# A change to a kernel

A Trainium2 kernel in raw Bass. Each change is traced through the code before it is run; then its result is given, and at the end why.

## The inputs

From the reference program:

~~~python
kernel_name = 'mk_xattn_ffn_d4_seqx_r8_c213b9'
~~~

The reference program's inputs, by name, type and shape:

~~~text
x: float32 [32, 64, 128]
ctx_1024: float32 [32, 64, 128]
_lenS2: int32 [32]
mask_BxS2_bk0: bool [32, 64]
L0_xattn_igate_w: float32 [4, 384]
L0_xattn_igate_b: float32 [4]
L0_xattn_fgate_w: float32 [4, 384]
L0_xattn_fgate_b: float32 [4]
L0_xattn_out_w: float32 [128]
L0_ffn_router_w: float32 [8, 128]
L0_ffn_w1: float32 [8, 256, 128]
L0_ffn_b1: float32 [8, 256]
L0_ffn_w2: float32 [8, 128, 256]
L0_ffn_b2: float32 [8, 128]
L1_xattn_Wq: float32 [128, 1024]
L1_xattn_Wk: float32 [128, 1024]
L1_xattn_Wv: float32 [128, 1024]
L1_xattn_Wo: float32 [1024, 128]
L1_xattn_q_norm_w: float32 [64]
L1_xattn_k_norm_w: float32 [64]
L1_ffn_gate_w: float32 [8, 128]
L1_ffn_up_w: float32 [8, 128, 128]
L1_ffn_up_b: float32 [8, 128]
L1_ffn_down_w: float32 [8, 128, 128]
L1_ffn_down_b: float32 [8, 128]
L1_ffn_sh_up_w: float32 [128, 128]
L1_ffn_sh_up_b: float32 [128]
L1_ffn_sh_down_w: float32 [128, 128]
L1_ffn_sh_down_b: float32 [128]
L2_xattn_sa_wq: float32 [128, 1024]
L2_xattn_sa_wk: float32 [128, 1024]
L2_xattn_sa_wv: float32 [128, 1024]
L2_xattn_sa_wo: float32 [1024, 128]
L2_xattn_sa_bo: float32 [128]
L2_xattn_ca_wq: float32 [128, 1024]
L2_xattn_ca_wk: float32 [128, 1024]
L2_xattn_ca_wv: float32 [128, 1024]
L2_xattn_ca_wo: float32 [1024, 128]
L2_xattn_ca_bo: float32 [128]
L2_xattn_ln1_g: float32 [128]
L2_xattn_ln1_b: float32 [128]
L2_xattn_ln2_g: float32 [128]
L2_xattn_ln2_b: float32 [128]
L2_xattn_ln3_g: float32 [128]
L2_xattn_ln3_b: float32 [128]
L2_xattn_fc1_w: float32 [128, 512]
L2_xattn_fc1_b: float32 [512]
L2_xattn_fc2_w: float32 [512, 128]
L2_xattn_fc2_b: float32 [128]
L2_ffn_ternary_weight: int32 [128, 128]
L2_ffn_bias: float32 [128]
L2_ffn_act_scale: float32 []
L3_xattn_Wq: float32 [128, 128]
L3_xattn_bq: float32 [128]
L3_xattn_Wk: float32 [128, 128]
L3_xattn_bk: float32 [128]
L3_xattn_Wv: float32 [128, 128]
L3_xattn_bv: float32 [128]
L3_xattn_Wo: float32 [128, 128]
L3_xattn_bo: float32 [128]
L3_ffn_W_in: float32 [128, 512]
L3_ffn_b_in: float32 [512]
L3_ffn_W_out: float32 [512, 128]
L3_ffn_b_out: float32 [128]
~~~

## The kernel

This version passes the check below. Parts that the changes do not touch are left out, as marked.

~~~python
from contextlib import ExitStack
import concourse.bass as bass
from concourse import mybir
F32 = mybir.dt.float32
I32 = mybir.dt.int32
U32 = mybir.dt.uint32
U8 = mybir.dt.uint8
ALU = mybir.AluOpType
ACT = mybir.ActivationFunctionType
AX = mybir.AxisListType.X
ABSMAX = bass.bass_isa.ReduceOp.absmax
P = 128
B, S, D = 32, 64, 128
T = B * S
TILES = T // P
PAIRS = TILES // 2
PT = 2 * P
# ... lines 18 to 20 left out
BUMP = 64
# ... lines 22 to 32 left out
WIDTH = sum(n for _, n in SECTIONS)
ROWS = ["out_w", "sa_bo", "ca_bo", "ln1_g", "ln1_b", "ln2_g", "ln2_b", "ln3_g", "ln3_b", "fc2_b",
        "tern_b", "l3_bo", "l3_bout"]
class Stage:
    def __init__(self, index, units, before, sems, reps=PAIRS, ring=6):
# ... lines 38 to 40 left out
        self.filled0, self.base = (before.filled0 + len(before.units) * before.reps, {
            e: before.base[e] + before.per[e] * before.reps for e in "av"}) if before else (0, {"a": BUMP, "v": BUMP})
        self.per = {e: sum(1 for _, k in units if k == e) for e in "av"}
        self.ring = ring
    def bank(self, name):
        return self.names.index(name) % self.ring
    def filled(self, p, name):
        return p * len(self.units) + (self.filled0 + self.names.index(name) + 1)
# ... lines 49 to 52 left out
    def emptied(self, p, name):
        return self._emptied(p, self.names.index(name), 0)
    def emptied_before(self, p, name):
        return self._emptied(p, self.names.index(name), 1)
    def bank_free(self, p, name):
        j = self.names.index(name)
        if j >= self.ring:
            return self._emptied(p, j - self.ring, 0)
        last = max(k for k in range(len(self.units)) if k % self.ring == j % self.ring)
        return self._emptied(p, last, 1)
def build_program(nc, wpack, x_in, ctx_in, ctxT_in, rows_in, moeb_in, lens_in, mask_in, tern_in, scale_in, out,
                  layers=8):
    es = ExitStack()
    with es:
# ... lines 67 to 70 left out
        W = sb("weights", [P, WIDTH])
        wcol, at = {}, 0
# ... lines 73 to 75 left out
        def w(name):
            a, n = wcol[name]
            return W[:, a:a + n]
        x_all = sb("x_all", [P, TILES, D])
        xT_all = sb("xT_all", [P, T])
        ctxT_all = sb("ctxT_all", [P, T])
        tok_all = sb("tok_all", [P, TILES, D])
# ... lines 83 to 85 left out
        moeb = sb("moeb", [9, 2, D])
        ternw = sb("ternw", [P, D])
        ident = sb("ident", [P, P])
        xs = sb("xs", [P, PT])
        cs = sb("cs", [P, PT])
        xn = sb("xn", [P, 2, D])
# ... lines 92 to 97 left out
        euler = sb("euler", [P, 16])
        work = sb("work", [P, 12288])
        small = sb("small", [P, 512])
        iota8 = sb("iota8", [P, 16])
        ix = sb("ix", [P, 2, 8], U32)
# ... lines 103 to 118 left out
        def bank(i):
            return big[:, i, :]
        ybank = bank(6)[:, 0:PT].rearrange("p (u d) -> p u d", u=2)
# ... lines 122 to 125 left out
        def row(name, n=2):
            i = ROWS.index(name)
            return rows[:, i:i + 1, :].to_broadcast([P, n, D])
        def pair(ap3, p):
            return ap3[:, bass.ds(2 * p, 2), :]
        def cols(ap2, p):
            return ap2[:, bass.ds(PT * p, PT)]
        weights_in = [sem(f"weights_in{i}") for i in range(5)]
# ... lines 134 to 138 left out
        banks_filled = sem("banks_filled")
        act_emptied = sem("act_emptied")
        dve_emptied = sem("dve_emptied")
        y_filled = sem("y_filled")
        xn_ready = sem("xn_ready")
        xt_filled = sem("xt_filled")
        xt_stored = sem("xt_stored")
        staged = sem("staged")
        inputs_used = sem("inputs_used")
# ... lines 148 to 152 left out
        sems = {"a": act_emptied, "v": dve_emptied}
        stages = []
        def stage(units, reps=PAIRS):
            s = Stage(len(stages), units, stages[-1] if stages else None, sems, reps)
            stages.append(s)
            return s
        def pipelined(these, mixing, inputs, late, tail=[]):
# ... lines 160 to 169 left out
        lstm.pro = stage([("gates", "a")], 1)
        lstm.body = stage(lstm_units, PAIRS - 1)
        lstm.epi = stage([u for u in lstm_units if u[0] != "gates"], 1)
        def moe_units(nu, nd, lag):
            u = [("route", "v"), ("up0", "a"), ("up1", "a")]
            ups, downs = list(range(2, nu)), list(range(nd))
            per = nu / nd
            done = 2
            for d in downs:
                need = min(nu, int(per * (d + 1) + 0.99) + lag)
                while done < need:
                    u.append((f"up{done}", "a"))
                    done += 1
                if d == nd - 1:
                    u.append(("combT", "v"))
                u.append((f"down{d}", "v"))
            return u
        moe0 = stage(moe_units(8, 4, 2))
        scores4 = [(f"s{u}{half}", "v") for u in range(2) for half in range(2)]
        mixing8 = [(f"{k}{u}{n}", "a") for k in "po" for u in range(2) for n in range(2)]
# ... lines 190 to 196 stand in the diff
        tern = stage([])
        att3 = stage([])
        att3.pro = stage([("qk", "a")], 1)
        att3.one = stage(scores4 + [("qk", "a"), ("p00", "a"), ("p01", "a"), ("v", "v"), ("p10", "a"), ("p11", "a")], 1)
        att3.body = stage(scores4 + [("o", "v"), ("qk", "a"), ("p00", "a"), ("p01", "a"), ("oT", "a"), ("v", "v"),
                                   ("p10", "a"), ("p11", "a")], PAIRS - 2)
        att3.epi = stage(scores4 + [("o", "v"), ("p00", "a"), ("p01", "a"), ("oT", "a"), ("v", "v"), ("p10", "a"),
                                    ("p11", "a"), ("o_last", "v"), ("oT_last", "a")], 1)
        hid3 = stage([("up0", "a"), ("up1", "a")])
        out3 = stage([])
        plan = {0: [], 1: [lstm], 2: [moe0], 3: [att1], 4: [moe1], 5: [satt, catt, ffn2], 6: [tern], 7: [att3],
                8: [hid3, out3]}
        run = [s for k in range(layers + 1) for s in plan[k]]
        weight_group = {lstm: 0, moe0: 1, att1: 2, moe1: 3}
        class Handoff:
            def __init__(self, name, n):
                self.sem, self.n = sem(name), n
            def at(self, p, k):
                return self.sem, p * self.n + k
# ... lines 216 to 218 left out
        def norm_stats(v, src, held=main):
            st, mv, var, _ = held
            for u in range(2):
                v.bn_stats(st[:, u, :], src[:, u, :])
            v.drain()
            for u in range(2):
                v.bn_aggr(mv[:, u, :], st[:, u, :])
            v.drain()
            v.tensor_scalar(var, mv[:, :, 1], 1e-5, None, ALU.add).then_inc(var_ready, 1)
        def norm_apply(v, src, dst, value, held=main):
            _, mv, _, rstd = held
            v.wait_ge(rstd_ready, value)
            for u in range(2):
                ins = v.tensor_scalar(dst[:, u, :], src[:, u, :], mv[:, u, 0:1], rstd[:, u:u + 1],
                                      ALU.subtract, ALU.mult)
            return ins
# ... lines 235 to 242 left out
        def root(s, p, k):
            return p * roots[s][1] + (roots[s][0] + k)
        def take_root(g, s, p, k):
            g.wait_ge(var_ready, root(s, p, k))
            _, _, var, rstd = inner if s is ffn2 and k == 1 else main
            g.tensor_tensor(rstd, var, nhalf[:, 0:2], ALU.pow).then_inc(rstd_ready, 1)
        def store_normed(v, s, p):
            pass
        def turn_normed(pe, g):
            pe.wait_ge(xn_ready, g)
            pe.wait_ge(xt_stored, g)
            for u in range(2):
                ins = pe.transpose(xtbank[:, u * P:(u + 1) * P], xn[:, u, :], ident[:])
            ins.then_inc(xt_filled, 1)
        settled = sem("settled")
        def settle(pe):
            pe.sem_inc(settled, 1)
        def store_turned(act, g, p):
            act.wait_ge(xt_filled, g + BUMP)
            act.activation(cols(xT_all, p), xtbank, ACT.Copy).then_inc(xt_stored, 1)
        def g_of(s, p):
            return p + PAIRS * stages_run.index(s)
# ... lines 265 to 273 left out
        def first_vector(v):
# ... lines 275 to 281 left out
            v.tensor_scalar(var16, mv16[:, :, 1], 1e-5, None, ALU.add).then_inc(var_ready, 1)
            v.wait_ge(weights_in[0], 16)
            gw = w("gates").rearrange("p (g k n) -> p g k n", g=2, k=3)
            v.tensor_tensor(gw[:, :, 1, :], gw[:, :, 1, :], gw[:, :, 2, :], ALU.add).then_inc(gates_merged, 1)
            v.wait_ge(rstd_ready, 1)
            for p in range(PAIRS):
                if p:
                    v.wait_ge(xt_filled, p + BUMP)
# ... lines 290 to 293 left out
                ins.then_inc(xn_ready, 1)
# ... lines 295 to 319 left out
        def steps_lstm(eng, part):
            s = lstm
            for ring, this, nxt in ((s.pro, False, True), (s.body, True, True), (s.epi, True, False)):
                if eng is nc.tensor:
                    eng.wait_ge(act_emptied, ring.base["a"])
                    eng.wait_ge(dve_emptied, ring.base["v"])
# ... lines 326 to 331 left out
        def lstm_tensor(pe):
            s = lstm
            gw = w("gates").rearrange("p (k n) -> p k n", k=6)
            def part(ring, i, p, this, nxt, last=True):
                if nxt:
# ... lines 337 to 339 left out
                    bk = bank(ring.bank("gates"))
# ... lines 341 to 373 left out
                if this:
# ... lines 375 to 378 left out
                    bk = bank(ring.bank("num"))
# ... lines 380 to 392 left out
        def lstm_scalar(act):
            s = lstm
            def part(ring, i, p, this, nxt, last=True):
                if nxt:
                    act.wait_ge(banks_filled, ring.filled(i, "gates"))
                    bk = bank(ring.bank("gates"))
                    act.activation(lstm_ig, bk[:, 0:PT], ACT.Identity, bias=w("gate_bias")[:, 0:1])
                    act.activation(lstm_z, bk[:, PT:2 * PT], ACT.Identity,
                                   bias=w("gate_bias")[:, 1:2]).then_inc(act_emptied, 1)
                if this and last:
                    store_turned(act, g_of(s, p - 1), before(act, p - 1 if isinstance(p, int) else p + (PAIRS - 1)))
                if this:
# ... lines 405 to 407 left out
                    act.activation(lstm_em.rearrange("p (u h) -> p u h", u=2), m8[:, :, :, 0], ACT.Exp,
                                   scale=-1.0).then_inc(act_emptied, 1)
                    act.activation(lstm_D, lstm_D, ACT.Exp).then_inc(h_lstm["D"].sem, 1)
# ... lines 411 to 419 left out
                if nxt:
# ... lines 421 to 424 left out
                    for h in range(2):
                        ins = act.activation(lstm_R[:, h, :], lstm_G, ACT.Identity, scale=negrow2[:, h:h + 1],
                                             bias=row1h[:, h:h + 1])
# ... lines 428 to 433 left out
        def lstm_vector(v):
# ... lines 435 to 489 left out
            def scaled(p):
# ... lines 491 to 499 left out
            def ending(p):
                v.wait_ge(xt_filled, g_of(s, p) + BUMP)
                norm_apply(v, xr, xn, root(s, p, 1)).then_inc(xn_ready, 1)
            def part(ring, i, p, this, nxt, last=True):
                v.drain()
                if this:
                    exponent(ring, i)
                if nxt:
                    magnitude(ring, i, p + 1)
                if this:
                    decayed(ring, i, p)
                if this and last:
                    scaled(p - 1)
                if nxt:
                    scans(p + 1)
                if this:
                    if last:
                        ending(p - 1)
                    divided(ring, i, p)
# ... lines 519 to 521 left out
        lg = small[:, 0:16].rearrange("p (u e) -> p u e", u=2)
        mx8 = small[:, 16:32].rearrange("p (u e) -> p u e", u=2)
        ds8 = small[:, 32:48].rearrange("p (u e) -> p u e", u=2)
        es8 = small[:, 48:64].rearrange("p (u e) -> p u e", u=2)
        idxf = small[:, 64:68].rearrange("p (u e) -> p u e", u=2)
        tsum = small[:, 68:70]
        wtop = small[:, 70:74].rearrange("p (u e) -> p u e", u=2)
        comb = small[:, 80:98].rearrange("p (u e) -> p u e", u=2)
        comb2 = small[:, 100:116].rearrange("p (u e) -> p u e", u=2)
        combT = small[:, 128:384]
        hT = work[:, 0:4096].rearrange("p (c t) -> p c t", t=PT)
        prod = work[:, 4096:4096 + 2304]
        def moe(tag, s, pre, experts, chunks, func, layer):
# ... lines 535 to 539 left out
            asked = Handoff(f"{tag}_exp_asked", 1)
            given = Handoff(f"{tag}_exp_given", 1)
            comb_ready = Handoff(f"{tag}_comb_ready", 1)
            upw = w(pre + "_up").rearrange("p (c f) -> p c f", f=P)
            dnw = w(pre + "_down").rearrange("p (c f) -> p c f", f=D)
            def tensor(pe):
                pe.wait_ge(weights_in[weight_group[s]], 16)
                with pe.Fori(0, PAIRS) as p:
                    g = g_of(s, p)
                    pe.wait_ge(staged, g + 1 - PAIRS)
                    for n, name in enumerate(s.names):
# ... lines 551 to 553 left out
                        bk = bank(s.bank(name))
# ... lines 555 to 566 left out
                        else:
# ... lines 568 to 570 left out
                            pe.wait_ge(*s.emptied(p, f"up{last // 2}"))
# ... lines 572 to 579 left out
                        if name == ups[-1]:
                            pe.drain().then_inc(inputs_used, 1)
                        if name == downs[-2]:
                            turn_normed(pe, g)
                    pe.wait_ge(*s.emptied(p, "combT"))
# ... lines 585 to 587 left out
                    ins.then_inc(y_filled, 1)
            def scalar(act):
                act.preload_act_table(func)
                with act.Fori(0, PAIRS) as p:
                    for name in ups:
                        j = int(name[2:])
                        act.wait_ge(banks_filled, s.filled(p, name))
                        for c in range(2 * j, min(2 * j + 2, nch)):
                            ins = act.activation(hT[:, c, :], bank(s.bank(name))[:, (c % 2) * PT:(c % 2 + 1) * PT],
                                                 func, bias=w(pre + "_upb")[:, c:c + 1])
                        ins.then_inc(act_emptied, 1)
                    store_turned(act, g_of(s, p), before(act, p))
            def vector(v):
                def sort(p):
                    v.wait_ge(banks_filled, s.filled(p, "route"))
                    v.tensor_copy(lg, bank(s.bank("route"))[:, 0:16].rearrange("p (u e) -> p u e", u=2)) \
                        .then_inc(dve_emptied, 1)
                    v.drain()
                    for u in range(2):
                        v.max(mx8[:, u, :], lg[:, u, :])
                    v.drain()
                    v.tensor_tensor(ds8, mx8, mx8[:, :, 0:1].to_broadcast([P, 2, 8]), ALU.subtract) \
                        .then_inc(asked.sem, 1)
                    for u in range(2):
                        v.max_index(ix[:, u, :], mx8[:, u, :], lg[:, u, :])
                    v.drain()
                    v.tensor_copy(idxf, ix[:, :, 0:2])
                def weigh(p):
                    v.wait_ge(*given.at(p, 1))
# ... lines 617 to 641 left out
                    v.tensor_tensor(comb[:, :, 0:8], comb[:, :, 0:8], comb2, ALU.add).then_inc(comb_ready.sem, 1)
                def combine(p):
                    v.drain()
                    for name in s.names[1:]:
                        if name.startswith("up"):
                            continue
                        v.wait_ge(banks_filled, s.filled(p, name))
                        if name == "combT":
                            v.tensor_copy(combT[0:experts, :], bank(s.bank(name))[0:experts, 0:PT]) \
                                .then_inc(dve_emptied, 1)
# ... lines 652 to 654 left out
                        bk = bank(s.bank(name)).rearrange("p (u e d) -> p u e d", u=2, e=2)
# ... lines 656 to 658 left out
                        ins.then_inc(dve_emptied, 1)
                    v.drain()
                def add_up(p):
# ... lines 662 to 666 left out
                    v.wait_ge(y_filled, p + yb(s))
# ... lines 668 to 671 left out
                def ending(p):
                    v.wait_ge(xt_filled, g_of(s, p) + BUMP)
                    ins = norm_apply(v, xr, xn, root(s, p, 1))
                    if layer == 1:
                        v.drain()
                        ins = v.tensor_tensor(pair(tok_all, p), xn[:], row("sa_bo"), ALU.add)
                    ins.then_inc(xn_ready, 1)
                def step(p, last=True):
                    v.drain()
                    sort(p)
                    if last:
                        add_up(p - 1)
                    weigh(p)
                    if last:
                        ending(p - 1)
                    combine(p)
                if experts == 9:
                    v.memset(comb[:, :, 8:9], 1.0)
                step(0, last=False)
                with v.Fori(1, PAIRS) as p:
# ... lines 692 to 697 stand in the diff
            return tensor, scalar, vector, pool
        ystages = [s for s in run if s is not lstm and s is not hid3]
        def yb(s):
            return ystages.index(s) * PAIRS + 1
        qT = work[:, 0:2048].rearrange("p (c t) -> p c t", t=PT)
        kT = work[:, 2048:4096].rearrange("p (c t) -> p c t", t=PT)
        vv = work[:, 4096:6144].rearrange("p (u n) -> p u n", u=2)
        sm = work[:, 6144:8192].rearrange("p (u n) -> p u n", u=2)
        pT = work[:, 8192:10240].rearrange("p (u c t) -> p u c t", u=2, c=8)
        oT = work[:, 10240:12288].rearrange("p (u c t) -> p u c t", u=2, c=8)
        mxs = small[:, 0:32].rearrange("p (u g) -> p u g", u=2)
        rs = small[:, 32:64].rearrange("p (u g) -> p u g", u=2)
        ssq = small[:, 64:128]
        rsq = small[:, 128:192]
        def soft_in(v, s, i, p, u, neg, h):
            every = sm[:, u, :].rearrange("p (g k) -> p g k", k=S)
            if neg is not None:
                for half in range(2):
                    v.wait_ge(banks_filled, s.filled(i, f"s{u}{half}"))
                    v.tensor_tensor(sm[:, u, 512 * half:512 * half + 512].rearrange("p (c k) -> p c k", k=P),
                                    bank(s.bank(f"s{u}{half}")).rearrange("p (c k) -> p c k", k=P),
                                    cols(neg, p)[:, None, u * P:(u + 1) * P].to_broadcast([P, 4, P]), ALU.add) \
                        .then_inc(dve_emptied, 1)
# ... lines 721 to 726 left out
            for half in range(2):
                v.wait_ge(banks_filled, s.filled(i, f"s{u}{half}"))
# ... lines 729 to 731 left out
            for half in range(2):
                v.tensor_tensor(every[:, 8 * half:8 * half + 8, :],
                                bank(s.bank(f"s{u}{half}")).rearrange("p (g k) -> p g k", k=S),
                                mxs[:, u, 8 * half:8 * half + 8, None].to_broadcast([P, 8, S]), ALU.subtract) \
                    .then_inc(dve_emptied, 1)
            v.drain().then_inc(h["arg"].sem, 1)
        def soft_exp(act, p, u, scale, h):
            act.wait_ge(*h["arg"].at(p, u + 1))
            act.activation(sm[:, u, :], sm[:, u, :], ACT.Exp, scale=scale).then_inc(h["exp"].sem, 1)
        def soft_out(v, p, u, h):
            every = sm[:, u, :].rearrange("p (g k) -> p g k", k=S)
            v.wait_ge(*h["exp"].at(p, u + 1))
# ... lines 744 to 749 left out
        def probs_turned(pe, s, i, p, u, ready):
            pe.wait_ge(*ready.at(p, u + 1))
            for half in range(2):
                name = f"p{u}{half}"
                pe.wait_ge(*s.bank_free(i, name))
# ... lines 755 to 758 left out
        def store_probs(act, s, i, u):
            for half in range(2):
                act.wait_ge(banks_filled, s.filled(i, f"p{u}{half}"))
                act.activation(pT[:, u, 4 * half:4 * half + 4, :].rearrange("p c t -> p (c t)"),
                               bank(s.bank(f"p{u}{half}")), ACT.Copy).then_inc(act_emptied, 1)
        def steps(eng, s, part):
            for ring, this, nxt in ((s.pro, False, True), (s.body, True, True), (s.epi, True, False)):
                if eng is nc.tensor:
                    eng.wait_ge(act_emptied, ring.base["a"])
                    eng.wait_ge(dve_emptied, ring.base["v"])
# ... lines 769 to 774 left out
        def attention(tag, s, wq, wk, wv, wo, normed, group, neg, end):
# ... lines 776 to 782 left out
            scale = 64.0 ** -0.5
# ... lines 784 to 789 left out
            def scores(pe, s, i, u):
                for half in range(2):
                    pe.wait_ge(*s.bank_free(i, f"s{u}{half}"))
                    settle(pe)
                for hp in range(8):
                    half, c = hp % 2, hp // 2
                    bk = bank(s.bank(f"s{u}{half}"))
# ... lines 797 to 804 left out
            def project(pe, s, i):
                if normed:
                    for u in range(2):
                        for c in range(4):
                            src, wt = (xs, wq) if c < 2 else (cs, wk)
                            pe.wait_ge(*s.bank_free(i, f"tok{u}{c}"))
# ... lines 811 to 814 left out
                for c in range(8):
                    wt, src = (wq, xs) if c < 4 else (wk, vsrc)
                    pe.wait_ge(*s.bank_free(i, f"qk{c}"))
# ... lines 818 to 821 left out
            def values(pe, s, i):
                for c in range(4):
                    u, n = c // 2, c % 2
                    pe.wait_ge(*s.bank_free(i, f"v{c}"))
# ... lines 826 to 839 left out
            def mix(pe, s, i, u):
# ... lines 841 to 845 left out
                for hp in range(8):
                    half, place = hp % 2, 4 * (hp % 2) + hp // 2
                    for b in range(2):
                        bk = bank(s.bank(f"o{u}{b}"))
# ... lines 850 to 856 left out
            def tensor(pe):
# ... lines 858 to 865 left out
                def part(ring, i, p, this, nxt, last=True):
# ... lines 867 to 896 left out
            def scalar(act):
                def part(ring, i, p, this, nxt, last=True):
# ... lines 899 to 931 left out
                            act.activation(rsq, rsq, ACT.Exp, scale=-0.5).then_inc(h["root"].sem, 1)
# ... lines 933 to 976 left out
                        ins.then_inc(h["scaled"].sem, 1)
# ... lines 978 to 1017 left out
        def end_residual(bias=None):
# ... lines 1019 to 1046 left out
        def ffn_tensor(pe):
            s = ffn2
            pe.wait_ge(xn_ready, g_of(s, 0))
            def up(p):
# ... lines 1051 to 1053 left out
            def down(p):
                pe.wait_ge(*s.emptied(p, "up1"))
                pe.wait_ge(*y_read.at(p, 1))
                down_product(pe, w("fc2"), hT)
# ... lines 1058 to 1072 left out
        def down_product(pe, weights, hidden, y=None):
# ... lines 1074 to 1080 left out
        def ffn_scalar(act):
            s = ffn2
            def hidden(p):
# ... lines 1084 to 1216 left out
        def att3_tensor(pe):
# ... lines 1218 to 1243 left out
            def part(ring, i, p, turn):
# ... lines 1245 to 1266 left out
                if ring is not s.epi:
# ... lines 1268 to 1270 left out
                    bk = bank(ring.bank("qk"))
# ... lines 1272 to 1302 left out
        def att3_scalar(act):
# ... lines 1304 to 1308 left out
            def queries(ring, i):
                act.wait_ge(banks_filled, ring.filled(i, "qk"))
                bk = bank(ring.bank("qk"))
# ... lines 1312 to 1314 left out
            def part(ring, i, p, turn):
                if ring is s.pro:
                    queries(ring, i)
                    return
                if turn == 1:
                    store_turned(act, g_of(s, p), before(act, p))
                soft_exp(act, p, 0, 8.0 ** -0.5, h3)
                if ring is not s.epi:
                    queries(ring, i)
                soft_exp(act, p, 1, 8.0 ** -0.5, h3)
                for half in range(2):
                    act.wait_ge(banks_filled, ring.filled(i, f"p0{half}"))
                    act.activation(pT[:, 0, 4 * half:4 * half + 4, :].rearrange("p c t -> p (c t)"),
                                   bank(ring.bank(f"p0{half}")), ACT.Copy).then_inc(act_emptied, 1)
                if turn == 2:
                    store_turned(act, g_of(s, p) - 1, p - 2)
                if ring is not s.one:
                    heads_turned(ring, i, "oT")
                for half in range(2):
                    act.wait_ge(banks_filled, ring.filled(i, f"p1{half}"))
                    act.activation(pT[:, 1, 4 * half:4 * half + 4, :].rearrange("p c t -> p (c t)"),
                                   bank(ring.bank(f"p1{half}")), ACT.Copy).then_inc(act_emptied, 1)
                if ring is s.epi:
                    store_turned(act, g_of(s, p), p - 1)
                    heads_turned(ring, i, "oT_last")
# ... lines 1340 to 1349 left out
        def att3_vector(v):
# ... lines 1351 to 1359 left out
            def part(ring, i, p, turn):
                if ring is s.pro:
                    v.tensor_copy(vx[:, :, 16:18], parity[:, None, :].to_broadcast([P, 32, 2]))
                    return
                v.drain()
                soft_in(v, ring, i, p, 0, None, h3)
                if turn == 2:
                    end3[1](v, s, p - 2)
                soft_in(v, ring, i, p, 1, None, h3)
                if ring is not s.one:
                    divided(ring, i, "o")
                v.wait_ge(banks_filled, ring.filled(i, "v"))
                v.tensor_tensor(vx[:, :, 0:16].rearrange("p g (a e) -> p g a e", a=2),
                                bank(ring.bank("v")).rearrange("p (g a e) -> p g a e", a=2, e=8),
                                parity[:, None, :, None].to_broadcast([P, 32, 2, 8]), ALU.mult) \
                    .then_inc(dve_emptied, 1)
                v.drain().then_inc(h3["values"].sem, 1)
                if ring is not s.one:
                    end3[0](v, s, p - 1)
                if ring is s.epi:
                    end3[1](v, s, p - 1)
                    divided(ring, i, "o_last")
                    end3[0](v, s, p)
                    end3[1](v, s, p)
# ... lines 1384 to 1404 left out
        def hid3_scalar(act):
# ... lines 1406 to 1408 left out
            with act.Fori(0, PAIRS // 4) as quad:
                for k in range(4):
                    p = quad * 4 + k
                    for j in range(2):
                        act.wait_ge(banks_filled, s.filled(p, f"up{j}"))
# ... lines 1414 to 1417 left out
                        ins.then_inc(act_emptied, 1)
# ... lines 1419 to 1426 left out
        def quantise_weights(v):
            v.wait_ge(weights_in[4], 16)
# ... lines 1429 to 1451 left out
        def columns_max(g):
            g.wait_ge(weights_in[4], 16)
            g.partition_all_reduce(wsc[:, 0:512], w("l3_in"), P, ABSMAX).then_inc(amax_given, 1)
        def hid3_vector(v):
# ... lines 1456 to 1462 left out
            v.tensor_reduce(amax[:, 0:1], amax[:, 4:6], AX, ALU.max).then_inc(amax_asked, 1)
# ... lines 1464 to 1470 left out
            with v.Fori(0, PAIRS) as p:
                v.wait_ge(*s.emptied(p, "up1"))
# ... lines 1473 to 1475 left out
            v.tensor_reduce(amax[:, 0:1], small[:, 0:PAIRS], AX, ALU.max).then_inc(amax_asked, 1)
# ... lines 1477 to 1485 left out
        def out3_scalar(act):
            act.wait_ge(hq_scale_known, 1)
            with act.Fori(0, PAIRS // 4) as quad:
                for k in range(4):
                    units = hid[:, :, bass.ds(PT * (quad * 4 + k), PT)]
                    act.activation(units, units, ACT.Copy, scale=amax[:, 2:3]).then_inc(hq_scaled.sem, 1)
        def out3_tensor(pe):
            with pe.Fori(0, PAIRS // 2) as j:
                for k in range(2):
                    pe.wait_ge(*hq_ready.at(2 * j + k, 1))
                    down_product(pe, w("l3_out"), hqs[k], (ybank, xtbank.rearrange("p (u d) -> p u d", u=2))[k])
        def out3_vector(v):
            s = out3
            def rounding(p, k):
                v.wait_ge(*hq_scaled.at(p, 1))
# ... lines 1501 to 1503 left out
            def output(p, k):
                v.wait_ge(y_filled, p + yb(s))
# ... lines 1506 to 1513 left out
                    output(2 * j + k, k)
                    rounding(2 * j + (2 + k), k)
            for k in range(2):
                output(PAIRS - 2 + k, k)
        prog = {}
        if lstm in run:
            for k, n in (("rows", 1), ("operands", 1), ("scans", 1), ("abs", 1), ("ln", 1), ("D", 1), ("hvar", 1), ("hroot", 1)):
                h_lstm[k] = Handoff("lstm_" + k, n)
            def lstm_pool(g, p):
                g.wait_ge(*h_lstm["hvar"].at(p, 1))
                g.tensor_tensor(lstm_hq, lstm_hs, nhalf[:, 0:8], ALU.pow).then_inc(h_lstm["hroot"].sem, 1)
            prog[lstm] = (lstm_tensor, lstm_scalar, lstm_vector, lstm_pool)
        if moe0 in run:
            prog[moe0] = moe("m0", moe0, "m0", 8, 2, ACT.Gelu, 0)
# ... lines 1528 to 1534 stand in the diff
            prog[catt] = attention("ca", catt, "ca_wq", "ca_wk", "ca_wv", "ca_wo", False, 4, neg_mask,
                                   end_decoder("ln2_g", "ln2_b", "fc2_b"))
            prog[ffn2] = (ffn_tensor, ffn_scalar, ffn_vector, None)
        if tern in run:
            prog[tern] = (tern_tensor, tern_scalar, tern_vector, None)
        if att3 in run:
            prog[att3] = (att3_tensor, att3_scalar, att3_vector, None)
        if hid3 in run:
            prog[hid3] = (hid3_tensor, hid3_scalar, hid3_vector, None)
            prog[out3] = (out3_tensor, out3_scalar, out3_vector, None)
        def stage_inputs(g, s, p):
            k = g_of(s, p)
            g.wait_ge(xt_stored, k + 2 - PAIRS)
            g.wait_ge(inputs_used, k + 1 - PAIRS)
            if s not in (att3, lstm):
                g.tensor_copy(xs[:], cols(xT_all, p))
            if s in (lstm, att1, catt, att3):
                g.tensor_copy(cs[:], cols(ctxT_all, p))
            if s is lstm:
                g.tensor_tensor(lstm_q, cols(xT_all, p)[:, None, :].to_broadcast([P, 4, PT]),
                                quarter[:, :, None].to_broadcast([P, 4, PT]), ALU.mult)
            g.drain().then_inc(staged, 1)
# ... lines 1557 to 1567 left out
        def take_last(g, pending):
            s, early = pending
            if early:
                early(g, PAIRS - 1)
            for k in range(roots[s][1] if s is not first else 0):
                take_root(g, s, PAIRS - 1, k + 1)
        block = es.enter_context(nc.Block())
        @block.sync
        def _(sp):
            sp.dma_start(x_all[:], x_in.rearrange("(t p) d -> p t d", p=P)).then_inc(x_in_done, 16)
            bounds = ["gates", "m0_router", "a1_wq", "m1_router", "sa_wq", None]
            for i in range(5):
                a = wcol[bounds[i]][0]
                z = wcol[bounds[i + 1]][0] if bounds[i + 1] else WIDTH
                if i == 1:
                    sp.dma_start(ctxT_all[:], ctxT_in).then_inc(ctx_in_done, 16)
                    sp.dma_start(tok_all[:], ctx_in.rearrange("(t p) d -> p t d", p=P)).then_inc(ctx_in_done, 16)
                    sp.dma_start(rows[:], rows_in.partition_broadcast(P)).then_inc(rest_in, 16)
                    sp.dma_start(moeb[:], moeb_in).then_inc(rest_in, 16)
# ... lines 1587 to 1590 left out
                sp.dma_start(W[:, a:z], wpack[:, a:z]).then_inc(weights_in[i], 16)
            if layers < 8:
                sp.wait_ge(xn_ready, PAIRS * len(stages_run))
                sp.dma_start(out.rearrange("(t p) d -> p t d", p=P), x_all[:]).then_inc(out_stored, 16)
                sp.wait_ge(out_stored, 16)
            else:
                with sp.Fori(0, PAIRS) as p:
                    sp.wait_ge(out_ready, p + 1)
                    sp.dma_start(out[bass.ds(PT * p, PT), :].rearrange("(u p) d -> p u d", p=P),
                                 pair(x_all, p)).then_inc(out_stored, 16)
                sp.wait_ge(out_stored, 16 * PAIRS)
        @block.gpsimd
        def _(g):
# ... lines 1604 to 1628 left out
            g.drain().then_inc(inputs_used, 1)
            g.wait_ge(var_ready, 1)
            g.tensor_tensor(rstd16, var16, nhalf[:, 0:TILES], ALU.pow).then_inc(rstd_ready, 1)
            g.wait_ge(ctx_in_done, 32)
            pending = (first, None)
            for s in run + [None]:
                if s in (hid3, out3):
                    if s is hid3:
                        take_last(g, pending)
                        hid3_pool(g)
                        pending = None
                    continue
                if s is None:
                    if pending:
                        take_last(g, pending)
                    continue
                if pending[1]:
                    pending[1](g, PAIRS - 1)
                if s is tern:
                    take_last(g, (pending[0], None))
                    g.drain().then_inc(staged, PAIRS)
                    with g.Fori(0, PAIRS - 1) as p:
                        take_root(g, s, p, 1)
# ... lines 1652 to 1657 stand in the diff
                if s is ffn2 and tern in run:
                    fill_tern(g)
                if s is att3:
                    att3_pool(g, s.pro, 0)
                    att3_pool(g, s.one, 0)
                    stage_inputs(g, s, 1)
                    att3_pool(g, s.body, 0)
                    stage_inputs(g, s, 2)
                    take_root(g, s, 0, 1)
                    with g.Fori(2, PAIRS - 1) as p:
                        att3_pool(g, s.body, p - 1)
                        stage_inputs(g, s, p + 1)
                        take_root(g, s, p - 1, 1)
                    take_root(g, s, PAIRS - 2, 1)
                    pending = (s, None)
                    continue
                if s in (att1, satt, catt):
                    stage_inputs(g, s, 1)
                    with g.Fori(1, PAIRS - 1) as p:
                        stage_inputs(g, s, p + 1)
                        take_root(g, s, p - 1, 1)
                    take_root(g, s, PAIRS - 2, 1)
                    pending = (s, None)
                    continue
                early = prog[s][3]
                if s is lstm:
                    stage_inputs(g, s, 1)
                    early(g, 0)
                    with g.Fori(1, PAIRS - 1) as p:
                        stage_inputs(g, s, p + 1)
                        take_root(g, s, p - 1, 1)
                        early(g, p)
                    take_root(g, s, PAIRS - 2, 1)
# ... lines 1691 to 1697 stand in the diff
                        early(g, p)
                        take_root(g, s, p - 1, 1)
                        stage_inputs(g, s, p + 1)
                    early(g, PAIRS - 1)
                    take_root(g, s, PAIRS - 2, 1)
                    pending = (s, None)
                    continue
                with g.Fori(0, PAIRS - 1) as p:
                    if early:
                        early(g, p)
                    stage_inputs(g, s, p + 1)
                    for k in range(roots[s][1]):
                        take_root(g, s, p, k + 1)
                pending = (s, early)
        @block.vector
        def _(v):
# ... lines 1714 to 1731 left out
            v.drain().then_inc(xt_filled, BUMP)
            v.drain().then_inc(y_read.sem, 1)
            v.drain().then_inc(dve_emptied, BUMP)
# ... lines 1735 to 1743 left out
        def _(act):
            act.drain().then_inc(xt_stored, 1)
            act.wait_ge(consts_made, 1)
            act.drain().then_inc(act_emptied, BUMP)
# ... lines 1748 to 1752 left out
        def _(pe):
# ... lines 1754 to 1756 left out
            for s in run:
                pe.wait_ge(act_emptied, s.base["a"])
                pe.wait_ge(dve_emptied, s.base["v"])
                prog[s][0](pe)
def pack(i):
# ... lines 1762 to 1794 left out
    moeb = np.zeros((9, 2, D), np.float32)
    moeb[0:8, 0] = a["L0_ffn_b2"]
    moeb[0:8, 1] = a["L1_ffn_down_b"]
    moeb[8, 1] = a["L1_ffn_sh_down_b"]
# ... lines 1799 to 1818 left out
~~~

## The check

Each version is built for the chip and then run in the instruction-level simulator with its race detector on. The run must end, and the outputs must be finite and agree with the reference within bounds. A version can fail by a data race, a semaphore race, a deadlock, NaN or inf, wrong values, a read of memory that it has not written, or a refusal by the build. The simulator fills memory that was never written with NaN and refuses most reads of bytes that still belong to an earlier tile.

## Change 1, to the kernel above

~~~diff
--- before.py
+++ after.py
@@ -190,7 +190,12 @@
         values4 = [(f"v{c}", "a") for c in range(4)]
         att1 = pipelined(scores4, mixing8, [(f"tok{u}{c}", "a") for u in range(2) for c in range(4)],
                          values4 + [(f"turn{u}{c}", "av"[c % 2]) for u in range(2) for c in range(4)])
-        moe1 = stage(moe_units(5, 5, 2))
+        moe1 = stage([])
+        ups5 = [(f"up{j}", "a") for j in range(5)]
+        spreads4 = [(f"b{g}", "v") for g in range(4)]
+        moe1.pro = stage([("route", "v")], 1)
+        moe1.body = stage([("combT", "a"), ("route", "v")] + ups5 + spreads4, PAIRS - 1)
+        moe1.epi = stage([("combT", "a")] + ups5 + spreads4, 1)
         satt = pipelined(scores4, mixing8, [(f"qk{c}", "a") for c in range(8)], values4)
         catt = pipelined(scores4, mixing8, [(f"qk{c}", "a") for c in range(8)], values4)
         ffn2 = stage([("up0", "a"), ("up1", "a")])
@@ -692,6 +697,213 @@
                     step(p)
                 add_up(PAIRS - 1)
                 ending(PAIRS - 1)
+            def pool(g, p):
+                g.wait_ge(*asked.at(p, 1))
+                g.tensor_tensor(es8, euler[:].rearrange("p (u e) -> p u e", u=2), ds8, ALU.pow).then_inc(given.sem, 1)
+            return tensor, scalar, vector, pool
+        def moe_shared(s):
+            asked = Handoff("m1_exp_asked", 1)
+            given = Handoff("m1_exp_given", 1)
+            comb_ready = Handoff("m1_comb_ready", 1)
+            y_taken = Handoff("m1_y_taken", 1)
+            upw = w("m1_up").rearrange("p (c f) -> p c f", f=P)
+            dnw = w("m1_down").rearrange("p (c f) -> p c f", f=D)
+            hidden = [work[:, 2304 * k:2304 * k + 2304].rearrange("p (c t) -> p c t", t=PT) for k in range(2)]
+            comb4 = small[:, 128:384].rearrange("p (u g e) -> p u g e", u=2, g=4)
+            chosen = small[:, 384:416].rearrange("p (n e) -> p n e", e=8)
+            chosen2 = small[:, 384:416].rearrange("p (u k e) -> p u k e", u=2, k=2)
+            idx4 = small[:, 64:68]
+            wtop4 = small[:, 70:74]
+            zsum = small[:, 74:76]
+            free = W[:, wcol["gates"][0]:wcol["gates"][0] + 768]
+            combT4 = [free[:, PT * k:PT * k + PT] for k in range(2)]
+            sel = free[:, 512:768].rearrange("p (i m) -> p i m", i=2)
+            def steps1(eng, part):
+                if eng is nc.tensor:
+                    eng.wait_ge(act_emptied, s.pro.base["a"])
+                    eng.wait_ge(dve_emptied, s.pro.base["v"])
+                part(s.pro, 0, -1, 1)
+                if eng is nc.tensor:
+                    eng.wait_ge(act_emptied, s.body.base["a"])
+                    eng.wait_ge(dve_emptied, s.body.base["v"])
+                part(s.body, 0, 0, 0)
+                part(s.body, 1, 1, 1)
+                with eng.Fori(1, PAIRS // 2 - 1) as j:
+                    for k in range(2):
+                        part(s.body, 2 * j + k, 2 * j + k, k, loop=True)
+                part(s.body, PAIRS - 2, PAIRS - 2, 0)
+                if eng is nc.tensor:
+                    eng.wait_ge(act_emptied, s.epi.base["a"])
+                    eng.wait_ge(dve_emptied, s.epi.base["v"])
+                part(s.epi, 0, PAIRS - 1, 1)
+            def tensor(pe):
+                def route(ring, i, p):
+                    pe.wait_ge(staged, g_of(s, p) + 1 - PAIRS)
+                    pe.wait_ge(*ring.bank_free(i, "route"))
+                    bk = bank(ring.bank("route"))
+                    for u in range(2):
+                        ins = pe.matmul(bk[:, 8 * u:8 * u + 8], xs[:, u * P:(u + 1) * P], w("m1_router"),
+                                        start=True, stop=True)
+                    ins.then_inc(banks_filled, 1)
+                    pe.drain().then_inc(inputs_used, 1)
+                def down(p, k, scaled):
+                    if not isinstance(p, int) or p:
+                        pe.wait_ge(*y_taken.at(p - 1, 1))
+                    settle(pe)
+                    pe.wait_ge(*scaled)
+                    for u in range(2):
+                        pe.matmul(ybank[:, u, :], combT4[k][0:9, u * P:(u + 1) * P], moeb[0:9, 1, :],
+                                  start=True, stop=False)
+                        for e in (8, 0, 1, 2, 3, 4, 5, 6, 7):
+                            ins = pe.matmul(ybank[:, u, :], hidden[k][:, e, u * P:(u + 1) * P], dnw[:, e, :],
+                                            start=False, stop=(e == 7))
+                    ins.then_inc(y_filled, 1)
+                def part(ring, i, p, k, loop=False):
+                    if ring is s.pro:
+                        route(ring, 0, 0)
+                        return
+                    pe.wait_ge(*comb_ready.at(p, 1))
+                    pe.wait_ge(*ring.bank_free(i, "combT"))
+                    for u in range(2):
+                        ins = pe.transpose(bank(ring.bank("combT"))[:, u * P:(u + 1) * P],
+                                           comb4[:, u, :, :].rearrange("p g e -> p (g e)"), ident[:])
+                    ins.then_inc(banks_filled, 1)
+                    if ring is s.body:
+                        settle(pe)
+                        route(ring, i, p + 1)
+                    for j in range(5):
+                        pe.wait_ge(*ring.bank_free(i, f"up{j}"))
+                        bk = bank(ring.bank(f"up{j}"))
+                        for c in range(2 * j, min(2 * j + 2, 9)):
+                            ins = pe.matmul(bk[:, (c % 2) * PT:(c % 2 + 1) * PT], upw[:, c, :], cols(xT_all, p),
+                                            start=True, stop=True)
+                        ins.then_inc(banks_filled, 1)
+                    pe.wait_ge(*ring.emptied(i, "combT"))
+                    for g in range(4):
+                        settle(pe)
+                        pe.wait_ge(*ring.bank_free(i, f"b{g}"))
+                    for e in range(2):
+                        for g in range(4):
+                            bk = bank(ring.bank(f"b{g}"))
+                            ins = pe.matmul(bk[:, e * PT:(e + 1) * PT], sel[32 * g:32 * g + 32, e, :],
+                                            combT4[k][32 * g:32 * g + 32, :], start=True, stop=True,
+                                            tile_position=(32 * g, 0))
+                            if e:
+                                ins.then_inc(banks_filled, 1)
+                    if loop:
+                        down(p - 1, 1 - k, ring.emptied_before(i, "b3"))
+                    elif p:
+                        down(p - 1, 1 - k, s.body.emptied(p - 1, "b3"))
+                    if loop or p > 1:
+                        turn_normed(pe, g_of(s, p) - 1)
+                    elif p == 0:
+                        turn_normed(pe, g_of(s, 0))
+                    if ring is s.epi:
+                        pe.wait_ge(*ring.emptied(i, "up4"))
+                        down(p, k, ring.emptied(i, "b3"))
+                        turn_normed(pe, g_of(s, p))
+                pe.wait_ge(weights_in[weight_group[s]], 16)
+                steps1(pe, part)
+            def scalar(act):
+                act.preload_act_table(ACT.Silu)
+                def part(ring, i, p, k, loop=False):
+                    if ring is s.pro:
+                        return
+                    act.wait_ge(banks_filled, ring.filled(i, "combT"))
+                    act.activation(combT4[k], bank(ring.bank("combT"))[:, 0:PT], ACT.Copy).then_inc(act_emptied, 1)
+                    for j in range(5):
+                        act.wait_ge(banks_filled, ring.filled(i, f"up{j}"))
+                        for c in range(2 * j, min(2 * j + 2, 9)):
+                            ins = act.activation(hidden[k][:, c, :],
+                                                 bank(ring.bank(f"up{j}"))[:, (c % 2) * PT:(c % 2 + 1) * PT],
+                                                 ACT.Silu, bias=w("m1_upb")[:, c:c + 1])
+                        ins.then_inc(act_emptied, 1)
+                    if loop or p > 1:
+                        store_turned(act, g_of(s, p) - 1, p - 2)
+                    elif p == 0:
+                        store_turned(act, g_of(s, 0), PAIRS - 1)
+                    if ring is s.epi:
+                        store_turned(act, g_of(s, p), p - 1)
+                steps1(act, part)
+            def vector(v):
+                def sort(ring, i, p):
+                    v.wait_ge(banks_filled, ring.filled(i, "route"))
+                    v.tensor_copy(lg, bank(ring.bank("route"))[:, 0:16].rearrange("p (u e) -> p u e", u=2)) \
+                        .then_inc(dve_emptied, 1)
+                    v.drain()
+                    for u in range(2):
+                        v.max(mx8[:, u, :], lg[:, u, :])
+                    v.drain()
+                    v.tensor_tensor(ds8, mx8, mx8[:, :, 0:1].to_broadcast([P, 2, 8]), ALU.subtract) \
+                        .then_inc(asked.sem, 1)
+                    for u in range(2):
+                        v.max_index(ix[:, u, :], mx8[:, u, :], lg[:, u, :])
+                    v.drain()
+                    v.tensor_copy(idxf, ix[:, :, 0:2])
+                    v.drain()
+                    v.tensor_tensor(chosen, iota8[:, None, 0:8].to_broadcast([P, 4, 8]),
+                                    idx4[:, :, None].to_broadcast([P, 4, 8]), ALU.is_equal)
+                def weigh(p):
+                    v.wait_ge(*given.at(p, 1))
+                    v.reduce_sum(zsum, es8, AX)
+                    v.tensor_tensor(tsum, es8[:, :, 0], es8[:, :, 1], ALU.add)
+                    v.drain()
+                    v.scalar_tensor_tensor(out=tsum, in0=zsum, scalar=1e-20, in1=tsum, op0=ALU.mult, op1=ALU.add)
+                    v.drain()
+                    v.reciprocal(tsum, tsum)
+                    v.drain()
+                    v.tensor_tensor(wtop, es8[:, :, 0:2], tsum[:, :, None].to_broadcast([P, 2, 2]), ALU.mult)
+                    v.drain()
+                    v.tensor_tensor(chosen, chosen, wtop4[:, :, None].to_broadcast([P, 4, 8]), ALU.mult)
+                    v.drain()
+                    v.tensor_tensor(comb4[:, :, :, 0:8], chosen2[:, :, 0, None, :].to_broadcast([P, 2, 4, 8]),
+                                    chosen2[:, :, 1, None, :].to_broadcast([P, 2, 4, 8]), ALU.add) \
+                        .then_inc(comb_ready.sem, 1)
+                def scale(ring, i, k):
+                    for g in range(4):
+                        v.wait_ge(*ring.emptied(i, f"up{g}"))
+                        v.wait_ge(banks_filled, ring.filled(i, f"b{g}"))
+                        own = hidden[k][:, 2 * g:2 * g + 2, :]
+                        v.tensor_tensor(own, bank(ring.bank(f"b{g}")).rearrange("p (c t) -> p c t", t=PT), own,
+                                        ALU.mult).then_inc(dve_emptied, 1)
+                def sum_up(p):
+                    v.wait_ge(y_filled, p + yb(s))
+                    v.tensor_tensor(pair(x_all, p), ybank, pair(x_all, p), ALU.add).then_inc(y_taken.sem, 1)
+                    v.drain()
+                    norm_stats(v, pair(x_all, p))
+                def ending(p):
+                    v.wait_ge(xt_filled, g_of(s, p) + BUMP)
+                    norm_apply(v, pair(x_all, p), xn, root(s, p, 1))
+                    v.drain()
+                    v.tensor_tensor(pair(tok_all, p), xn[:], row("sa_bo"), ALU.add).then_inc(xn_ready, 1)
+                def part(ring, i, p, k, loop=False):
+                    v.drain()
+                    if ring is s.pro:
+                        sort(ring, 0, 0)
+                        v.drain()
+                        weigh(0)
+                        return
+                    late = loop or p > 1
+                    if ring is s.body:
+                        sort(ring, i, p + 1)
+                    if late:
+                        sum_up(p - 2)
+                    scale(ring, i, k)
+                    if ring is s.body:
+                        weigh(p + 1)
+                    if late:
+                        ending(p - 2)
+                v.memset(small[:, 128:384], 0.0)
+                for e in range(2):
+                    v.reduce_sum(tsum[:, e:e + 1], ident[:, e:e + 103:34], AX)
+                v.drain()
+                v.memset(comb4[:, :, :, 8:9], 1.0)
+                v.tensor_copy(sel, tsum[:, :, None].to_broadcast([P, 2, P]))
+                steps1(v, part)
+                for p in (PAIRS - 2, PAIRS - 1):
+                    v.drain()
+                    sum_up(p)
+                    ending(p)
             def pool(g, p):
                 g.wait_ge(*asked.at(p, 1))
                 g.tensor_tensor(es8, euler[:].rearrange("p (u e) -> p u e", u=2), ds8, ALU.pow).then_inc(given.sem, 1)
@@ -1528,7 +1740,7 @@
         if att1 in run:
             prog[att1] = attention("a1", att1, "a1_wq", "a1_wk", "a1_wv", "a1_wo", True, 2, neg_len, end_residual())
         if moe1 in run:
-            prog[moe1] = moe("m1", moe1, "m1", 9, 1, ACT.Silu, 1)
+            prog[moe1] = moe_shared(moe1)
         if satt in run:
             prog[satt] = attention("sa", satt, "sa_wq", "sa_wk", "sa_wv", "sa_wo", False, 4, neg_mask,
                                    end_decoder("ln1_g", "ln1_b", "ca_bo"))
@@ -1652,6 +1864,20 @@
                     pending = (s, None)
                     continue
                 stage_inputs(g, s, 0)
+                if s is moe1:
+                    take_last(g, (pending[0], None))
+                    prog[s][3](g, 0)
+                    for p in range(2):
+                        stage_inputs(g, s, p + 1)
+                        prog[s][3](g, p + 1)
+                    with g.Fori(2, PAIRS - 1) as p:
+                        stage_inputs(g, s, p + 1)
+                        prog[s][3](g, p + 1)
+                        take_root(g, s, p - 2, 1)
+                    take_root(g, s, PAIRS - 3, 1)
+                    take_root(g, s, PAIRS - 2, 1)
+                    pending = (s, None)
+                    continue
                 if s is satt and hid3 in run:
                     columns_max(g)
                 take_last(g, (pending[0], None))
@@ -1691,7 +1917,7 @@
                     early(g, PAIRS - 1)
                     pending = (s, None)
                     continue
-                if s in (moe0, moe1):
+                if s is moe0:
                     early(g, 0)
                     stage_inputs(g, s, 1)
                     with g.Fori(1, PAIRS - 1) as p:
~~~

### Trace

1. Hunks in order.
 - Plan: `moe1` becomes an empty stage plus `pro` (route), `body` (11 units, 7 reps) and `epi` (10 units).
 - New `moe_shared`: `hidden[0/1]` at work 0:2304 and 2304:4608; `comb4` at small 128:384; `chosen` at small 384:416; `combT4` and `sel` inside the gates columns of `W`; a new semaphore `y_taken`.
 - `prog[moe1]` now calls it.
 - The Pool queue gets its own moe1 sequence.
 - The old Pool branch keeps moe0 only.

2. Banks. PAIRS = 2048/128/2 = 8.
 - Body ring of 6: combT 0, route 1, up0..up3 2..5, up4 0, b0..b3 1..4.
 - `bank_free`: up4 waits combT; b0 waits route; b1, b2, b3 wait up0, up1, up2. In the next trip combT waits up4, route waits b0, up0 waits b1 and up3 waits up3.
 - Epi: combT 0, up0..up4 1..5, b0..b3 0..3, guarded by combT, up0, up1, up2.
 - Each ring change is covered by the `ring.base` waits in `steps1`. Every fill in the PE code has one `banks_filled` increment, in unit order: combT, route, up0..up4, then b0..b3 on the e=1 matmuls.

3. Trips. `part` runs body p=0, p=1, then `Fori(1, 3)` with k=0,1 giving p=2..5, then p=6: 7 reps, as declared. Epi is p=7 with k=1. The parity k = p mod 2 holds throughout.

4. Can row-tiled spreads collide in PSUM? Row tile g writes only its own bank b{g}, and both e values of one bank use the same row tile. The Trainium skill's tensor engine page says matmuls start and end in program order, so the e=1 increment of g also covers e=0. Within one trip no two row tiles share a bank.

5. Is `sel` right? `ident[:, e:e+103:34]` takes columns e, e+34, e+68, e+102. The row sum is 1 on partitions 34g+e = 32g+(2g+e). Within group g that selects expert row 2g+e, which lands in columns e*PT of b{g} and multiplies `hidden[k][:, 2g:2g+2]`. The values match. A drain stands between the sums and the copy. PE reads `sel` only after `comb_ready`, which DVE raises later.

6. `comb4` is memset whole, drained, then column 8 is set to 1.0. `weigh` writes columns 0:8 in all four groups, so the transpose reads no unwritten bytes. Rows 0:9 of `combT4[k]` then give the bias product with `moeb[0:9, 1, :]`, the shared bias getting weight 1. Chunk 8 of hidden stays unscaled, as the shared expert needs. `weigh(p+1)` overwrites `comb4` after `scale` has waited for b3 of p, later on PE than the transposes of p.

7. Reuse of `hidden[k]` and `combT4[k]`. At p=2 ACT writes half 0 after combT and up fills of p=2. PE issued `down(0)` in part 1, before those fills, and matmuls finish in order. DVE's scaling of p=0 was awaited by `down(0)`. Is chunk 8 ready for `down(p-1)`? In body, combT's `bank_free` waits for up4 of the previous trip; in epi the base wait does so, and `down(7)` has `ring.emptied(i, "up4")`.

8. ybank. `down(q)` waits `y_taken.at(q-1, 1)` = q. In DVE part p, `sum_up(p-2)` comes before `scale`, and PE's `down(p-1)` wants exactly that count. `down(0)` skips the wait, but waits for b3 of p=0, which DVE empties after all its att1 work. Satt's first y product needs pair 0's softmax, whose DVE part follows `sum_up(7)`; the exact wait lines are left out.

9. Turning.
 - PE p=0 turns g_of(s,0), att1's pair 7; ACT stores column 7. p=1 turns none. p=2 turns g_of(s,1), pair 0; ACT stores column 0.
 - p=7 turns pair 5, then after `down(7)` pair 6; ACT stores columns 5 and 6. Pair 7 is left to satt, as the old loop left it.
 - `ending(p)` waits for the turn of pair p-1 before overwriting `xn`. Counts agree.

10. The ups now read `cols(xT_all, p)` and not `xs`. Who orders the ACT store? `route(p)` waited for `staged`, and Pool raised that after `xt_stored` reached g+2-PAIRS. New stores to column p-2 follow a turn issued after the ups of that pair. `inputs_used` rises once per route, 8 times, before `xs` is rewritten.

11. Pool order: stage 0, att1 root 7, early 0, stage 1, early 1, stage 2, early 2. Then for p=2..6: stage p+1, early p+1, root p-2. Then roots 5 and 6; root 7 stays pending. DVE part 2 does sort(3), sum_up(0), scale(2), weigh(3), ending(0), the same order of requests. Stage 7 needs att1's pair 7 stored, done in part 0. For p=6: sort(7), sum_up(4), weigh(7), ending(4) meets early 7, root 4. Final DVE work requests roots 6 and 7 in turn. No cycle appears.

12. Can DVE's scratch race? `es8` is rewritten by Pool only after `asked` for p+1, issued in DVE order after the drained reads of p; `ds8` is rewritten after `given(p)`. Reads after writes in `weigh` each have a drain. `chosen` is built in `sort` and read after several drains. `norm_stats` overwrites var after the earlier `ending` awaited its root.

13. Placement. Gates columns: `"p (k n)", k=6` with 128 columns each makes 768, matching the slice. Their readers belong to lstm, two stages earlier. rsq at small 128:192 overlaps the new memset, but its att1 use precedes DVE's last scores. Whether small 384:416 is held by something else is in left-out lines.

14. Operands: scaling reads one PSUM input and one SBUF input; PE operands start at 0, 32, 64, 96, as the tile positions say; Pool touches only SBUF. The builder's acceptance of `tile_position` without a size is not shown; nothing printed contradicts it.

15. Weighing: no printed line yields a fault. The riskiest new access is ACT's rewrite of `hidden[k]` against PE's delayed `down`, closed by program order of `down(p-1)` before the next fills together with `pe.wait_ge(*scaled)`. Remaining doubt lies in unseen lines for `small` and the gates columns. The forecast is a pass.

Verdict before the run: it passes the check (chance of passing: 77 in 100).

### Result

The version passed the check. It also gave the right result on a Trainium2 chip.

## Why change 1 passed

A near version failed with a data race:

~~~text
RaceCondition: Single-core race (core 0)
READ(weights) without proper synchronization with prior op WRITE(weights) that updates weights_in3 to 16, but this READ only waited on weights_in3 >= 0. The prior op is SDMA packets on HWDGE queue of SP (qSPDynamicHW) engines 0,1,2,3,4,5,6,7,8,9,10,11,12,13,14,15 (#12 on engine 0).
Prior Instruction I-64 :  SP DMACopy out=[dt.float32@weights_set+8988:[[22072, 128], [1, 2321]]] in=[dt.float32@wpack_set+8988:[[22072, 128], [1, 2321]]] queue=qSPDynamicHW mode=Copy oob_is_err=True cce_op=AluOpType.bypass single_packet=False ant_dge_precooked=True  update:S[weights_in3]+=16
[cut]
~~~

From that version to this one:

~~~diff
--- before.py
+++ after.py
@@ -800,7 +800,8 @@
                         turn_normed(pe, g_of(s, 0))
                     if ring is s.epi:
-                        settle(pe)
+                        pe.wait_ge(*ring.emptied(i, "up4"))
                         down(p, k, ring.emptied(i, "b3"))
                         turn_normed(pe, g_of(s, p))
+                pe.wait_ge(weights_in[weight_group[s]], 16)
                 steps1(pe, part)
             def scalar(act):
~~~

Every PE read of `m1_router`, `m1_up` and `m1_down` touches columns loaded by one DMA. Nothing else in the printed moe1 PE code waits for that DMA. `staged`, `comb_ready` and the bank waits follow activations and bank reuse. The code sets `weight_group` of moe1 to 3, and `pe.wait_ge(weights_in[weight_group[s]], 16)` stands before `steps1(pe, part)`, so the `pro` route matmuls are covered too. ScalarE's `m1_upb` read is ordered behind it through `banks_filled`.

The near version lacked that line. Its message names a WRITE(weights) raising weights_in3 to 16 and a READ that waited only for >= 0. The width of 2321 columns equals 8 + 1152 + 9 + 1152: router, up, bias and down. The reading instruction is not named; likely it is the first route matmul. The rule comes from the message, and from the Trainium skill's DMA page: only the full 16 means that all data landed.

The near version also had `settle(pe)` where this one has `pe.wait_ge(*ring.emptied(i, "up4"))`. In the epilogue, b3's release implies only up0 to up3, while `down` reads chunk 8. That wait orders ScalarE's last write before the read. The printed message does not show a fault there; a version lacking only that wait is not run.

The trace in hindsight. The forecast was right, but the decisive wait went unexamined: no step mentions `weights_in` or asks when moe1's weights land. Step 7 did close the other differing line, `ring.emptied(i, "up4")`. Step 15 rested the pass on the `hidden[k]` rewrite, which is sound but is not what the near version's message concerns.

Step 13 is false in "Their readers belong to lstm, two stages earlier": the plan runs lstm, moe0, att1, moe1, so lstm is three stages earlier.

Steps 8 and 13 leaned on left-out lines (satt's waits, other users of `small`), and step 14 left `tile_position` open. The result settles that the build accepts it and that the checker found no race there. The separate chip run gave the right result.

To carry over. When a stage's tensor routine is rewritten, check that its first weight read, prologue included, still follows the wait on that stage's own weight DMA. Check also that the last trip waits for every chunk that the final product reads.
